# A change to a kernel

A Trainium2 kernel in raw Bass. Each change is traced through the code before it is run; then its result is given, and at the end why.

## The inputs

The reference program's inputs, by name, type and shape:

~~~text
x: float32 [8, 56, 128]
ctx_1024: float32 [8, 1500, 128]
itok_BxS_0_255: int32 [8, 56]
L0_xattn_Wq: float32 [128, 128]
L0_xattn_Wkv: float32 [16, 128]
L0_xattn_Wc: float32 [128, 128]
L0_ffn_scale: float32 [128]
L0_ffn_gate_w: float32 [16, 128]
L0_ffn_gate_b: float32 [16]
L0_ffn_mlp1_w: float32 [16, 256, 128]
L0_ffn_mlp1_b: float32 [16, 256]
L0_ffn_mlp2_w: float32 [16, 128, 128]
L0_ffn_mlp2_b: float32 [16, 128]
L1_xattn_Wqkv: float32 [4, 384, 128]
L1_xattn_bqkv: float32 [4, 384]
L1_xattn_Wo: float32 [4, 128, 128]
L1_xattn_bo: float32 [4, 128]
L1_xattn_Wq_c: float32 [4, 128, 128]
L1_xattn_Wkv_c: float32 [4, 256, 128]
L1_xattn_Wo_c: float32 [4, 128, 128]
L1_xattn_Wg: float32 [4, 512, 128]
L1_xattn_Wu: float32 [4, 512, 128]
L1_xattn_Wd: float32 [4, 128, 512]
L1_xattn_n1: float32 [4, 128]
L1_xattn_n2: float32 [4, 128]
L1_xattn_n3: float32 [4, 128]
L1_xattn_nf: float32 [128]
L1_ffn_w1: float32 [512, 128]
L1_ffn_b1: float32 [512]
L1_ffn_w2: float32 [128, 512]
L1_ffn_b2: float32 [128]
~~~

## The kernel

This version passes the check below. Parts that the changes do not touch are left out, as marked.

~~~python
from contextlib import ExitStack
import numpy as np
import concourse.bass as bass
from concourse import mybir
F32 = mybir.dt.float32
BF16 = mybir.dt.bfloat16
I32 = mybir.dt.int32
U32 = mybir.dt.uint32
ALU = mybir.AluOpType
ACT = mybir.ActivationFunctionType
AX = mybir.AxisListType
D = 128
B = 8
L = 56
T = B * L
H = 16
DH = D // H
GR = 4
HG = H // GR
S = 1500
NL = 4
E = 16
TOPK = 4
FF = 512
FC = FF // D
HV = 2 * DH
CO = HV + 1
NEAR = 32
LOOKBACK = 128
KC = 125
NK = S // KC
SB = 500
UNITS = 4
PB = 2 * L
SCALE = float(1.0 / np.sqrt(np.float32(DH)))
WARM_SQ = 6
WARM_NORM = 9
NEG = -1e30
MAGIC = 12582912.0
LIMIT = 7.0
ALPHA = 1.702
WQ, WQR, WK, WKR, WV, WO, WQC, WKC, WVC, WOC = (i * D for i in range(10))
WATT = 10 * D
WG, WU, WD = 0, FF, 2 * FF
WFFN = 3 * FF
BQ, BQR, BK, BKR, BV, BO, N1, N2, N3 = range(9)
NP_ = 9
NDVE = 16
V_SCALE, V_NF, V_B2 = 0, 1, 2
V_B1 = 3
V_SEL = V_B1 + FC
V_ROW = V_SEL + HG
V_BASE = V_ROW + 2
V_B1G = V_BASE + UNITS
V_B1L = V_B1G + E
V_HEAD = V_B1L + E
NV = V_HEAD + H
class Chain:
    def __init__(self, eng, sem, start=0):
        self.eng, self.sem, self.start, self.n = eng, sem, start, 0
    def __call__(self, ins):
        self.n += 1
        ins.then_inc(self.sem, 1)
        self.eng.wait_ge(self.sem, self.start + self.n)
    def mark(self, ins):
        self.n += 1
        ins.then_inc(self.sem, 1)
        return self.start + self.n
def build(nc, a, out):
    ctx = ExitStack()
    with ctx:
        def sb(name, shape, dt=F32):
            return ctx.enter_context(nc.sbuf_tensor(name, shape, dt))
        def sem(name):
            return ctx.enter_context(nc.semaphore(name))
        ctxT = sb("ctxT", [D, B * S])
        arena = [0]
        def carve(*shape):
            n = int(np.prod(shape))
            assert arena[0] + n <= B * S
            flat = ctxT[:, arena[0]:arena[0] + n]
            arena[0] += n
            if len(shape) == 1:
                return flat
            names = "abcde"[:len(shape)]
            return flat.rearrange("p (" + " ".join(names) + ") -> p " + " ".join(names),
                                  **{c: m for c, m in zip(names[1:], shape[1:])})
# ... lines 88 to 101 left out
        vec = sb("vec", [D, NV])
# ... lines 103 to 118 left out
        cz = sb("cz", [PB, 4, L])
# ... lines 120 to 131 left out
        VB = sb("VB", [PB, B, 2, 2, 2, HV + 1])
        O = sb("O", [PB, 2, 2, D])
# ... lines 134 to 136 left out
        P = sb("P", [PB, 2, 2, 8, L])
        PT = sb("PT", [PB, 2, 2, 4, PB])
# ... lines 139 to 156 left out
        RING = 4
# ... lines 158 to 172 left out
        def bf16(ap):
            return ap.bitcast(BF16)
# ... lines 175 to 178 left out
        rb = bf16(carve(T // 2)[0:96])
        xg, sg, l1, l2, vv, ww, zz = (carve(2, T) for _ in range(7))
        arena[0] = 0
        Q4c = carve(B, HG, L)
# ... lines 183 to 209 left out
        PS = ctx.enter_context(nc.psum_tensor("PS", [D, 8, 512], F32))
        names = """warm_ready d_x d_vec d_wa0 d_ctx0 d_ctx1 d_ctx2 d_ctx3 d_gw d_seg d_cs d_par d_wA d_wF d_wq d_b2e
        ln_done on_ready ot_done oc_part con_ready cot_done hd_ready near_ready d_segrow near_known far_step d_gx far_kv gk_ready gv_ready far_vt gV_ready gq_ready fs_ready fm_ready fe_ready ft_ready fpt_ready fo_ready fO_ready ff_ready dve_fb dve_fh dve_c ww_ready x_ready xbias_ready bo_ready d_near d_ew0 d_ew1 d_ew2 d_ew3 d_out g0 g1 g2 g3
        consts pool_own dve_a dve_b dve_l dve_d act_a act_b act_l act_d pool_b
        mean_ready xc_ready sq_ready ms_ready rstd_ready norm_ready
        qp_done qp_copied cand_scores rows_ready mem_turned memT_ready kv_done
# ... lines 216 to 218 left out
        gate_done route_ready gexp_in gexp_done route_turned rb_ready
        e_glr xg_ready sg_ready l1_ready l2_ready vv_ready zz_ready y_done b_done
        wq_ready wq_turned wqT_ready max_in max_turned s_one s_bcast yq_ready up_done relu_done hq_ready down_done out_scaled out_ready""".split()
        s = {n: sem(n) for n in names}
        ctx.enter_context(nc.allow_non_contiguous_dma(reason="small vectors"))
        block = ctx.enter_context(nc.Block())
        def colv(c, n=1, p=D):
            return vec[0:p, c:c + n]
        def heads3(ap):
            return ap.rearrange("p (b l) -> p b l", b=B)
        @block.sync
        def _(sp):
            sp.dma_start(xin[:, :], a["xT"]).then_inc(s["d_x"], 16)
            sp.dma_start(vec[:, :], a["vec"]).then_inc(s["d_vec"], 16)
            sp.dma_start(wa0[:, :], a["wa0"]).then_inc(s["d_wa0"], 16)
            for u in range(UNITS):
# ... lines 235 to 249 left out
            sp.dma_start(wF[:, :], a["wF"][:, 0:WFFN]).then_inc(s["d_wF"], 16)
            with sp.Fori(0, E // RING - 1) as i:
                for k in range(RING):
                    sp.wait_ge(s["y_done"], i * RING + (k + 1))
                    sp.dma_start(ew[:, k, :], a["ew"][:, bass.ds((i + 1) * (RING * 3 * D) + k * 3 * D, 3 * D)])\
                        .then_inc(s[f"d_ew{k}"], 16)
            sp.wait_ge(s["near_known"], 1)
            short = sp.value_load(near_i[0:1, 0:1], min_val=0, max_val=1)
            def contexts(l):
                with sp.If(short == 0):
                    with sp.Fori(0, B) as b:
                        sp.wait_ge(s["far_step"], l * (B + 1) + b + 1)
                        sp.dma_start(gx, a["ctxT"][:, bass.ds(b * S, S)]).then_inc(s["d_gx"], 16)
            with sp.Fori(0, NL - 1) as l:
                contexts(l)
                sp.wait_ge(s["woc_done"], l + 1)
                sp.dma_start(wA[:, :], a["wA"][:, bass.ds((l + 1) * WATT, WATT)]).then_inc(s["d_wA"], 16)
                sp.wait_ge(s["d_done"], l + 1)
                sp.dma_start(wF[:, :], a["wF"][:, bass.ds((l + 1) * WFFN, WFFN)]).then_inc(s["d_wF"], 16)
            contexts(NL - 1)
            sp.wait_ge(s["out_ready"], 1)
# ... lines 271 to 273 left out
        def _(pool):
            own = Chain(pool, s["pool_own"])
            pool.memset(onesD[:, :], 1.0 / D).then_inc(s["consts"], 1)
            pool.memset(eps[:, 0:1], 1e-5).then_inc(s["consts"], 1)
            pool.memset(eps[:, 1:2], 1e-6).then_inc(s["consts"], 1)
            pool.memset(ones1[:, :], 1.0).then_inc(s["consts"], 1)
            pool.memset(warm[:, :], 1.0).then_inc(s["warm_ready"], 1)
            own(pool.memset(ident[:, :], 0.0))
            pool.affine_select(out=ident[:, :], in_=ident[:, :], compare_op=ALU.not_equal, fill=1.0,
                               base=0, pattern=[[-1, D]], channel_multiplier=1).then_inc(s["consts"], 1)
            pool.wait_ge(s["consts"], 5)
            pool.tensor_copy(identb[:, :], ident[:, :]).then_inc(s["consts"], 1)
            pool.memset(qpT[:, T:T + 8], 0.0).then_inc(s["consts"], 1)
            pool.memset(Kz[:, :, :, :], 0.0).then_inc(s["consts"], 1)
            own(pool.memset(VB[:, :, :, :, :, :], 0.0))
            pool.wait_ge(s["d_vec"], 16)
            for gg in range(2):
                pool.tensor_copy(VB[:, :, :, :, gg, HV:CO].rearrange("p b g j c -> p (b g j) c"),
                                 vec[0:PB, V_ROW + gg:V_ROW + gg + 1].unsqueeze(1).broadcast_to([PB, 4 * B, 1]))\
                    .then_inc(s["consts"], 1)
            own(pool.memset(fold[:, :], 0.0))
            for k in range(2):
                pool.affine_select(out=fold[:, :], in_=fold[:, :], compare_op=ALU.not_equal, fill=1.0, base=-k * L,
                                   pattern=[[-1, L]], channel_multiplier=1).then_inc(s["consts"], 1)
                pool.wait_ge(s["consts"], 11 + k)
            for u in range(UNITS):
                pool.wait_ge(s["rows_ready"], u + 1)
                pool.indirect_dma_start(out=mem[:, u, :], out_offset=None, in_=a["ctx"],
                                        in_offset=bass.IndirectOffsetOnAxis(ap=rows[:, u:u + 1], axis=0))\
                    .then_inc(s[f"g{u}"], 16)
            for u in range(UNITS):
                pool.wait_ge(s[f"g{u}"], 16)
            own(pool.memset(sel[:, :, :], 0.0))
            own(pool.memset(rb[:, :], 0.0))
            for k in range(3):
                own(pool.affine_select(out=sel[32 * k:32 * k + E, :, :], in_=sel[32 * k:32 * k + E, :, :],
                                       compare_op=ALU.not_equal, fill=1.0, base=0,
                                       pattern=[[-1, E], [0, D]], channel_multiplier=1))
            own(pool.iota(eio[:, :], pattern=[[1, E]], base=0, channel_multiplier=0))
            pool.tensor_copy(eiof[:, :], eio[:, :]).then_inc(s["consts"], 1)
            own(pool.memset(causal[:, :, :], 0.0))
            own(pool.memset(Kc[:, :, :, :], 0.0))
            own(pool.memset(Vc[:, :, :, :, :], 0.0))
            for g in range(GR):
                own(pool.memset(Vc[32 * g:32 * g + 32, :, :, g, HV:CO], 1.0))
            own(pool.iota(frow[:, :], pattern=[[1, SB]], base=0, channel_multiplier=0,
                          allow_small_or_imprecise_dtypes=True))
            own(pool.iota(krow[:, :], pattern=[[1, NEAR]], base=0, channel_multiplier=0))
            pool.tensor_copy(krowf[:, :], krow[:, :]).then_inc(s["consts"], 1)
            own(pool.memset(cz[:, :, :], 0.0))
            own(pool.affine_select(out=cz[:, 0, :], in_=cz[:, 0, :], compare_op=ALU.is_ge, fill=NEG,
                                   base=0, pattern=[[-1, L]], channel_multiplier=1))
            own(pool.affine_select(out=cz[:, 1, :], in_=cz[:, 1, :], compare_op=ALU.is_ge, fill=NEG,
                                   base=-L, pattern=[[-1, L]], channel_multiplier=1))
            own(pool.tensor_scalar(cz[:, 2, :], cz[:, 1, :], vec[0:PB, V_ROW + 1:V_ROW + 2], None, ALU.mult))
            own(pool.tensor_tensor(cz[:, 3, :], cz[:, 0, :], cz[:, 2, :], ALU.add))
            pool.tensor_copy(causal[:, :, :], cz[:, 3, :].unsqueeze(1).broadcast_to([PB, 8, L]))\
                .then_inc(s["consts"], 1)
            def gate(e, k, first):
                if not first or k >= 2:
                    pool.wait_ge(s["zz_ready"], e - 1)
                pool.wait_ge(s["sg_ready"], e + 1)
                pool.tensor_tensor(vv[:, k % 2, :], xg[:, k % 2, :], sg[:, k % 2, :], ALU.mult)\
                    .then_inc(s["vv_ready"], 1)
            for k in range(RING):
                gate(k, k, True)
            with pool.Fori(1, E // RING) as i:
                for k in range(RING):
                    gate(i * RING + k, k, False)
            pool.wait_ge(s["d_near"], 16)
            pool.wait_ge(s["x_ready"], 2)
            pool.tensor_copy(near4[:, :, :, :], near[:, :, :].unsqueeze(2).broadcast_to([D, B, GR, NEAR]))\
                .then_inc(s["near_ready"], 1)
        @block.tensor
        def _(pe):
            def mm1(dst, w, x, start=True, stop=True):
                return nc.tensor.matmul(dst, w, x, start=start, stop=stop)
            def stay_warm(n):
                for _ in range(n):
                    mm1(PS[:, 5, 0:8 * L], identb[:, :], warm[:, :])
            def mean(i, src):
                mm1(PS[:, 6, 0:T], onesD[:, :], src).then_inc(s["mean_ready"], 1)
            def mean_square(i):
                stay_warm(WARM_SQ)
                pe.wait_ge(s["sq_ready"], i + 1)
                mm1(PS[:, 7, 0:T], onesD[:, :], sq[:, :]).then_inc(s["ms_ready"], 1)
                stay_warm(WARM_NORM)
            def attention(r, masked):
                def scores(u):
                    if u == 0:
                        pe.wait_ge(s["q4_ready"], r + 1)
                        pe.wait_ge(s["kz_ready"], r + 1)
                    if u >= 2:
                        pe.wait_ge(s["sub_done"], r * UNITS + (u - 1))
                    for k in range(2):
                        b, bank = 2 * u + k, 2 * (u % 2) + k
                        if masked:
                            mm1(PS[0:PB, bank, 0:8 * L], identb[0:PB, 0:PB],
                                causal[:, :, :].rearrange("p c l -> p (c l)"), stop=False)
                        for jp in range(2):
                            last = mm1(PS[0:PB, bank, jp * GR * L:(jp + 1) * GR * L],
                                       Q4[:, b, 2 * jp:2 * jp + 2, :].rearrange("p j l -> p (j l)"),
                                       Kz[:, b, :, :].rearrange("p g l -> p (g l)"),
                                       start=not masked, stop=not masked or jp == 1)
                    last.then_inc(s["s_ready"], 1)
                def turn(u):
                    pe.wait_ge(s["exp_done"], r * UNITS + (u + 1))
                    if u >= 1:
                        pe.wait_ge(s["pt_ready"], r * UNITS + u)
                    for k in range(2):
                        for jp in range(2):
                            for G in range(2):
                                src = P[:, u % 2, k, jp * GR + 2 * G:jp * GR + 2 * G + 2, :]
                                last = nc.tensor.transpose(PS[0:PB, 4 + k, (jp * 2 + G) * PB:(jp * 2 + G + 1) * PB],
                                                           src.rearrange("p g l -> p (g l)"), ident[0:PB, 0:PB])
                    last.then_inc(s["turned"], 1)
# ... lines 390 to 403 left out
                def turn_back(u):
                    pe.wait_ge(s["on_ready"], r * UNITS + (u + 1))
                    for k in range(2):
                        last = mm1(PS[:, 6 + u % 2, 300 + k * L:300 + (k + 1) * L], O[:, u % 2, k, :], fold[:, :])
                    last.then_inc(s["ot_done"], 1)
# ... lines 409 to 423 left out
                turn_back(3)
            pe.wait_ge(s["consts"], 6)
            pe.wait_ge(s["warm_ready"], 1)
            pe.wait_ge(s["d_x"], 16)
# ... lines 428 to 432 left out
            for u in range(UNITS):
                if u == 0:
                    pe.wait_ge(s["consts"], 7)
                    pe.wait_ge(s["qp_copied"], 1)
                pe.wait_ge(s[f"d_ctx{u}"], 16)
                if u >= 2:
                    pe.wait_ge(s["rows_ready"], u - 1)
                for c in range(3):
                    n = min(512, S - c * 512)
                    for k in range(2):
                        b = 2 * u + k
                        last = mm1(PS[64 * k:64 * k + 64, 3 * (u % 2) + c, 0:n], qpT[:, b * L:b * L + 64],
                                   ctxT[:, b * S + c * 512:b * S + c * 512 + n])
                last.then_inc(s["cand_scores"], 1)
            for u in range(UNITS):
                pe.wait_ge(s[f"g{u}"], 16)
                last = nc.tensor.transpose(PS[:, 6, u * D:(u + 1) * D], mem[:, u, :], ident[:, :])
            last.then_inc(s["mem_turned"], 1)
            pe.wait_ge(s["memT_ready"], 1)
            mm1(PS[:, 7, 0:T], wa0[:, D:2 * D], memD[:, :, 0, :]).then_inc(s["kv_done"], 1)
            pe.wait_ge(s["rows_ready"], UNITS)
            for b in range(B):
                last = mm1(PS[0:PB, 4 + b // 4, (b % 4) * D:(b % 4 + 1) * D], memD[:, b, :, :].rearrange("p k l -> p (k l)"),
                           wa0[:, 2 * D:3 * D])
            last.then_inc(s["kv_done"], 1)
            attention(0, False)
            pe.wait_ge(s["o_ready"], UNITS)
            mm1(PS[:, 0, 0:T], wa0[:, 3 * D:4 * D], o[:, :]).then_inc(s["wo_done"], 1)
            pe.wait_ge(s["x_ready"], 1)
            mean(1, x1[:, :])
            mean_square(1)
            mean_square(2)
            pe.wait_ge(s["norm_ready"], 3)
            pe.wait_ge(s["d_gw"], 32)
            for u in range(UNITS):
                last = mm1(PS[0:PB, 0, u * E:(u + 1) * E], h[:, u * PB:(u + 1) * PB], gw[:, :])
            last.then_inc(s["gate_done"], 1)
            pe.wait_ge(s["route_ready"], 1)
            for u in range(UNITS):
                last = nc.tensor.transpose(PS[0:E, 1, u * PB:(u + 1) * PB], ge[:, u, :], ident[0:PB, 0:PB])
            last.then_inc(s["route_turned"], 1)
            pe.wait_ge(s["rb_ready"], 1)
            pe.wait_ge(s["d_b2e"], 16)
            mm1(PS[:, 6, 0:T], b2e[:, :], routeT[:, :], stop=False)
            def expert_up(e, k, i, first):
                bank = 3 * (k % 2)
                pe.wait_ge(s[f"d_ew{k % RING}"], (i + 1) * 16)
                if not first or k >= 2:
                    pe.wait_ge(s["zz_ready"], e - 1)
                mm1(PS[:, bank, 0:T], ew[:, k % RING, 0:D], h[:, :])
                mm1(PS[:, bank + 1, 0:T], ew[:, k % RING, D:2 * D], h[:, :])
                mm1(PS[:, bank + 2, 0:T], sel[:, bass.ds(e, 1), :].rearrange("p e d -> p (e d)"), rb[:, :])\
                    .then_inc(s["e_glr"], 1)
            def expert_down(e, k, stop=False):
                pe.wait_ge(s["zz_ready"], e + 1)
                mm1(PS[:, 6, 0:T], ew[:, k, 2 * D:3 * D], zz[:, k % 2, :], start=False, stop=stop)\
                    .then_inc(s["y_done"], 1)
            expert_up(0, 0, 0, True)
            for k in range(RING):
                if k + 1 < RING:
                    expert_up(k + 1, k + 1, 0, True)
                else:
                    expert_up(RING, 0, 1, False)
                expert_down(k, k)
            with pe.Fori(1, E // RING - 1) as i:
                for k in range(RING):
                    if k + 1 < RING:
                        expert_up(i * RING + (k + 1), k + 1, i, False)
                    else:
                        expert_up(i * RING + RING, 0, i + 1, False)
                    expert_down(i * RING + k, k)
            for k in range(RING):
                e = E - RING + k
                if k + 1 < RING:
                    expert_up(e + 1, k + 1, E // RING - 1, False)
                expert_down(e, k, stop=e == E - 1)
            pe.wait_ge(s["x_ready"], 2)
            mean(2, x2[:, :])
            mean_square(3)
            pe.wait_ge(s["consts"], 15)
            pe.wait_ge(s["near_ready"], 1)
            pe.wait_ge(s["xbias_ready"], 1)
            pe.wait_ge(s["near_known"], 1)
            short = pe.value_load(near_i[0:1, 0:1], min_val=0, max_val=1)
            def cross_long(l):
                with pe.Fori(0, B) as b:
                    pe.wait_ge(s["far_step"], l * (B + 1) + b + 1)
                    lb = l * B + b
                    pe.wait_ge(s["d_gx"], (lb + 1) * 16)
                    for c in range(3):
                        mm1(PS[:, c, 0:SB], wA[:, WKC:WKC + D], gx[:, c * SB:(c + 1) * SB])
# ... lines 524 to 529 left out
                    last.then_inc(s["far_vt"], 1)
                    with pe.Fori(0, H) as hh_:
                        t = lb * H + hh_
                        pe.wait_ge(s["gq_ready"], t + 1)
# ... lines 534 to 543 left out
                        for c in range(NK):
                            last = mm1(PS[0:L, 3, 0:DH], gPT[:, c, :], gV[:, c, bass.ds(hh_ * DH, DH)],
                                       start=c == 0, stop=c == NK - 1)
                        last.then_inc(s["fo_ready"], 1)
                    pe.wait_ge(s["fO_ready"], lb + 1)
                    mm1(PS[:, 4, 0:L], gOc, ident[0:L, 0:L]).then_inc(s["ff_ready"], 1)
            def cross_near(l):
                pe.wait_ge(s["q4c_ready"], l + 1)
                for u in range(UNITS):
                    mm1(PS[0:PB, u, :], identb[0:PB, 0:PB],
                        xbias[:, 2 * u:2 * u + 2, :].unsqueeze(2).broadcast_to([PB, 2, 2, GR * NEAR]), stop=False)
                    for k in range(2):
                        for jp in range(2):
                            b, col = 2 * u + k, (2 * k + jp) * GR * NEAR
                            last = mm1(PS[0:PB, u, col:col + GR * NEAR],
                                       Q4c[:, b, 2 * jp:2 * jp + 2, :].rearrange("p j l -> p (j l)"),
                                       Kc[:, b, :, :].rearrange("p g k -> p (g k)"),
                                       start=False, stop=k + jp == 2)
                    last.then_inc(s["cs_ready"], 1)
                def turn_near(u):
                    pe.wait_ge(s["cexp_done"], l * UNITS + (u + 1))
                    if u >= 2:
                        pe.wait_ge(s["cpt_ready"], l * UNITS + (u - 1))
                    for c in range(4):
                        last = nc.tensor.transpose(PS[:, 4 + u % 2, c * PB:(c + 1) * PB],
                                                   Pc[:, u, GR * c:GR * c + GR, :].rearrange("p g k -> p (g k)"),
                                                   ident[0:PB, 0:PB])
                    last.then_inc(s["cturned"], 1)
                def values_near(u):
                    pe.wait_ge(s["cpt_ready"], l * UNITS + (u + 1))
                    if u >= 2:
                        pe.wait_ge(s["oc_part"], l * UNITS + (u - 1))
                    for k in range(2):
                        for jp in range(2):
                            at = (k * 2 * GR + jp) * CO
                            last = mm1(PS[0:PB, 6 + u % 2, at - jp * CO:at - jp * CO + 8 * CO]
                                       .rearrange("p (g j c) -> p g j c", g=GR, j=2)[:, :, jp, :],
                                       PTc[:, u, 2 * k + jp, :], Vc[:, 2 * u + k, jp, :, :])
                    last.then_inc(s["cpv_done"], 1)
                def turn_back_near(u):
                    pe.wait_ge(s["con_ready"], l * UNITS + (u + 1))
                    for k in range(2):
                        last = mm1(PS[:, 6 + u % 2, 300 + k * L:300 + (k + 1) * L], O[:, u % 2, k, :], fold[:, :])
                    last.then_inc(s["cot_done"], 1)
# ... lines 588 to 598 left out
                turn_back_near(3)
            with pe.Fori(0, NL) as l:
                mean_square(l * 3 + 4)
                pe.wait_ge(s["norm_ready"], l * 3 + 5)
# ... lines 603 to 619 left out
                pe.wait_ge(s["bo_ready"], l + 1)
                attention(l + 1, True)
                pe.wait_ge(s["o_ready"], (l + 1) * UNITS + UNITS)
                mm1(PS[:, 0, 0:T], wA[:, WO:WO + D], o[:, :]).then_inc(s["wo_done"], 1)
                mean_square(l * 3 + 5)
                pe.wait_ge(s["norm_ready"], l * 3 + 6)
                mm1(PS[:, 1, 0:T], wA[:, WQC:WQC + D], h[:, :]).then_inc(s["qc_done"], 1)
                with pe.If(short == 1):
                    cross_near(l)
                with pe.If(short == 0):
                    cross_long(l)
                pe.wait_ge(s["oc_ready"], l + 1)
# ... lines 632 to 635 left out
                def ffn_up(c):
                    if c >= 2:
                        pe.wait_ge(s["m_ready"], l * FC + (c - 1))
                    bank = 2 * (c % 2)
                    mm1(PS[:, bank, 0:T], wF[:, WG + c * D:WG + (c + 1) * D], h[:, :]).then_inc(s["g_done"], 1)
                    mm1(PS[:, bank + 1, 0:T], wF[:, WU + c * D:WU + (c + 1) * D], h[:, :]).then_inc(s["u_done"], 1)
                def ffn_down(c):
                    pe.wait_ge(s["m_ready"], l * FC + (c + 1))
                    return mm1(PS[:, 4, 0:T], wF[:, WD + c * D:WD + (c + 1) * D], mm[:, c, :],
                               start=c == 0, stop=c == FC - 1)
# ... lines 646 to 665 left out
            def largest(i):
                pe.wait_ge(s["max_in"], i + 1)
                nc.tensor.transpose(PS[0:1, 5, 0:D], s11[:, 0:1], ident[:, :]).then_inc(s["max_turned"], 1)
                pe.wait_ge(s["s_one"], i + 1)
                mm1(PS[:, 4, 0:1], ones1[:, :], s11[0:1, 2:3]).then_inc(s["s_bcast"], 1)
# ... lines 671 to 681 left out
        def _(act):
            def fn(dst, src, f, **kw):
                return nc.scalar.activation(dst, src, f, **kw)
            def norm(i, src, e):
                fn(sq[:, :], src, ACT.Square).then_inc(s["sq_ready"], 1)
                act.wait_ge(s["ms_ready"], i + 1)
                fn(rs[:, :], PS[:, 7, 0:T], ACT.Ln, bias=eps[:, e:e + 1]).then_inc(s["ln_done"], 1)
                act.wait_ge(s["ln_done"], i + 1)
                fn(rs[:, :], rs[:, :], ACT.Exp, scale=-0.5).then_inc(s["rstd_ready"], 1)
            def values_out(r):
                v = PS[0:PB, 4:6, :].rearrange("p k (b c) -> p (k b) c", c=D)
                for gg in range(2):
                    last = fn(VB[:, :, :, :, gg, 0:HV].rearrange("p b g j c -> p (b g) j c"),
                              v.rearrange("p b (g h c) -> p (b g) h c", g=2, h=4)[:, :, 2 * gg:2 * gg + 2, :],
                              ACT.Copy, scale=vec[0:PB, V_ROW + gg:V_ROW + gg + 1])
                last.then_inc(s["vb_ready"], 1)
            def keys_out(src):
                for g in range(GR):
                    last = fn(Kz[32 * g:32 * g + 32, :, g, :], heads3(src[32 * g:32 * g + 32]), ACT.Copy)
                last.then_inc(s["kz_ready"], 1)
            def attention(r):
                def exps(u):
                    act.wait_ge(s["sub_done"], r * UNITS + (u + 1))
                    v = P[:, u % 2, :, :, :].rearrange("p k c l -> p (k c l)")
                    fn(v, v, ACT.Exp, scale=SCALE).then_inc(s["exp_done"], 1)
                def evac(u):
                    act.wait_ge(s["turned"], r * UNITS + (u + 1))
                    if u >= 2:
                        act.wait_ge(s["pv_done"], r * UNITS + (u - 1))
                    fn(PT[:, u % 2, :, :, :].rearrange("p k c q -> p k (c q)"), PS[0:PB, 4:6, 0:4 * PB],
                       ACT.Copy).then_inc(s["pt_ready"], 1)
                def out_part(u):
                    act.wait_ge(s["ot_done"], r * UNITS + (u + 1))
                    fn(o[:, 2 * u * L:2 * (u + 1) * L], PS[:, 6 + u % 2, 300:300 + 2 * L], ACT.Copy)\
                        .then_inc(s["o_ready"], 1)
# ... lines 717 to 728 left out
            act.preload_act_table_set("natural_log_exp_and_others")
            act.wait_ge(s["consts"], 6)
            act.wait_ge(s["xc_ready"], 1)
            norm(0, xc[:, :], 0)
# ... lines 733 to 735 left out
            fn(memD[:, :, :, :], PS[:, 6, :].rearrange("p (b l) -> p b l", b=B)[:, :, 0:L].unsqueeze(2)
               .broadcast_to([D, B, 2, L]), ACT.Copy).then_inc(s["memT_ready"], 1)
            act.wait_ge(s["consts"], 12)
            act.wait_ge(s["d_vec"], 16)
            act.wait_ge(s["kv_done"], 1)
# ... lines 741 to 749 left out
            fn(ge[:, :, :], ge[:, :, :], ACT.Exp).then_inc(s["gexp_done"], 1)
            def expert(e, k, first):
                bank = 3 * (k % 2)
                act.wait_ge(s["e_glr"], e + 1)
                if not first or k >= 2:
                    act.wait_ge(s["zz_ready"], e - 1)
                fn(l1[:, k % 2, :], PS[:, bank + 1, 0:T], ACT.Identity,
                   bias=vec[:, bass.ds(e + V_B1L, 1)]).then_inc(s["l1_ready"], 1)
                act.wait_ge(s["xg_ready"], e + 1)
                fn(sg[:, k % 2, :], xg[:, k % 2, :], ACT.Sigmoid, scale=ALPHA).then_inc(s["sg_ready"], 1)
            for k in range(RING):
                expert(k, k, True)
# ... lines 762 to 770 left out
                def exps_near(u):
                    act.wait_ge(s["csub_done"], l * UNITS + (u + 1))
                    v = Pc[:, u, :, :].rearrange("p c k -> p (c k)")
                    fn(v, v, ACT.Exp, scale=SCALE).then_inc(s["cexp_done"], 1)
                def evac_near(u):
                    act.wait_ge(s["cturned"], l * UNITS + (u + 1))
                    fn(PTc[:, u, :, :].rearrange("p c q -> p (c q)"), PS[:, 4 + u % 2, 0:4 * PB],
                       ACT.Copy).then_inc(s["cpt_ready"], 1)
                def out_part_near(u):
                    act.wait_ge(s["cot_done"], l * UNITS + (u + 1))
                    fn(o[:, 2 * u * L:2 * (u + 1) * L], PS[:, 6 + u % 2, 300:300 + 2 * L], ACT.Copy)\
                        .then_inc(s["oc_part"], 1)
# ... lines 783 to 810 left out
            with act.Fori(0, NL) as l:
# ... lines 812 to 835 left out
                norm(l * 3 + 5, xl[:, :], 1)
                with act.If(short == 1):
                    cross_near(l)
                with act.If(short == 0):
                    cross_long(l)
                act.wait_ge(s["x_ready"], l * 3 + 4)
# ... lines 842 to 857 left out
        def _(dve):
            v_ = nc.vector
            def layer_norm(i, k, src, dst):
                dve.wait_ge(s["mean_ready"], i + 1)
                v_.tensor_tensor(xc[:, :], src, PS[:, 6, 0:T], ALU.subtract).then_inc(s["xc_ready"], 1)
                dve.wait_ge(s["xc_ready"], i + 1)
                dve.wait_ge(s["rstd_ready"], k + 1)
                v_.tensor_tensor(dst, xc[:, :], rs[:, :], ALU.mult).then_inc(s["norm_ready"], 1)
            def rms_norm(k, src, w, dst):
                dve.wait_ge(s["rstd_ready"], k + 1)
                v_.scalar_tensor_tensor(dst, src, w, rs[:, :], ALU.mult, ALU.mult).then_inc(s["norm_ready"], 1)
            def queries_out(dst, src, ready):
                for j in range(HG):
                    last = v_.tensor_scalar(dst[:, :, j, :], heads3(src), colv(V_SEL + j), None, ALU.mult)
                last.then_inc(s[ready], 1)
            def normalise(u, own, done, n, back, ready):
                dve.wait_ge(s[done], n + (u + 1))
                v = PS[0:PB, 6 + u % 2, 0:16 * CO].rearrange("p (c x) -> p c x", x=CO)
                own(v_.reciprocal(rcp[:, u % 2, :].unsqueeze(2), v[:, :, HV:CO]))
                own(v_.tensor_tensor(wgt[:, u % 2, :, :], rcp[:, u % 2, :].unsqueeze(2).broadcast_to([PB, 16, 2]),
                                     vec[0:PB, V_ROW:V_ROW + 2].unsqueeze(1).broadcast_to([PB, 16, 2]), ALU.mult))
                if u >= 2:
                    dve.wait_ge(s[back], n + (u - 1))
                v_.tensor_tensor(O[:, u % 2, :, :].rearrange("p k (c j d) -> p (k c) j d", j=2, d=DH),
                                 v[:, :, 0:HV].rearrange("p c (j d) -> p c j d", j=2),
                                 wgt[:, u % 2, :, :].unsqueeze(3).broadcast_to([PB, 16, 2, DH]), ALU.mult)\
                    .then_inc(s[ready], 1)
            def attention(r, own):
                def softmax(u):
                    dve.wait_ge(s["s_ready"], r * UNITS + (u + 1))
                    src = PS[0:PB, 2 * (u % 2):2 * (u % 2) + 2, 0:8 * L].rearrange("p k (c l) -> p k c l", l=L)
                    m = mxs[:, u % 2, :].rearrange("p (k c) -> p k c", k=2)
                    own(v_.tensor_reduce(m, src, AX.X, ALU.max))
                    if u >= 2:
                        dve.wait_ge(s["turned"], r * UNITS + (u - 1))
                    v_.tensor_tensor(P[:, u % 2, :, :, :], src, m.unsqueeze(3).broadcast_to([PB, 2, 8, L]),
                                     ALU.subtract).then_inc(s["sub_done"], 1)
                def out(u):
                    normalise(u, own, "pv_done", r * UNITS, "ot_done", "on_ready")
# ... lines 897 to 917 left out
            dve.wait_ge(s["d_wq"], 32)
            v_.tensor_reduce(sw[:, 0:FC], w1n[:, :, :], AX.X, ALU.max, apply_absolute_value=True)
            own(v_.tensor_reduce(sw[:, FC:FC + 1], w2n[:, :], AX.X, ALU.max, apply_absolute_value=True))
            own(v_.tensor_scalar(sw[:, 0:5], sw[:, 0:5], 1e-8, 1.0 / 127.0, ALU.max, ALU.mult))
            own(v_.reciprocal(swi[:, 0:5], sw[:, 0:5]))
            for c in range(FC):
                v_.tensor_scalar(wt[:, 0, c * D:(c + 1) * D], w1n[:, c, :], swi[:, c:c + 1], MAGIC, ALU.mult, ALU.add)
            own(v_.tensor_scalar(wt[:, 1, :], w2n[:, :], swi[:, FC:FC + 1], MAGIC, ALU.mult, ALU.add))
            own(v_.tensor_scalar(wt[:, :, :], wt[:, :, :], -MAGIC, -128.0, ALU.add, ALU.max))
            v_.tensor_scalar(wqb[:, :, :], wt[:, :, :], 127.0, None, ALU.min).then_inc(s["wq_ready"], 1)
            attention(0, own)
            dve.wait_ge(s["wo_done"], 1)
            v_.tensor_tensor(x1[:, :], xin[:, :], PS[:, 0, 0:T], ALU.add).then_inc(s["x_ready"], 1)
            layer_norm(1, 1, x1[:, :], xh[:, :])
            dve.wait_ge(s["norm_ready"], 2)
            rms_norm(2, xh[:, :], colv(V_SCALE), h[:, :])
            dve.wait_ge(s["gate_done"], 1)
            dve.wait_ge(s["d_gw"], 32)
            own(v_.tensor_tensor(gl[:, :, :], PS[0:PB, 0, 0:UNITS * E].rearrange("p (u e) -> p u e", e=E),
                                 gb[:, :].unsqueeze(1).broadcast_to([PB, UNITS, E]), ALU.add))
            for u in range(UNITS):
                v = v_.max(gm8[:, u, :], gl[:, u, :])
            own(v)
            for u in range(UNITS):
                v = v_.max_index(gi8[:, u, :], gm8[:, u, :], gl[:, u, :])
            own(v)
            dve.wait_ge(s["consts"], 13)
            own(v_.tensor_copy(gif[:, :, :], gi8[:, :, 0:TOPK]))
            v_.tensor_tensor(ge[:, :, :], gl[:, :, :], gm8[:, :, 0:1].broadcast_to([PB, UNITS, E]), ALU.subtract)\
                .then_inc(s["gexp_in"], 1)
            own(v_.tensor_tensor(eq[:, :, :, :],
                                 eiof[:, :].unsqueeze(1).unsqueeze(3).broadcast_to([PB, UNITS, E, TOPK]),
                                 gif[:, :, :].unsqueeze(2).broadcast_to([PB, UNITS, E, TOPK]), ALU.is_equal))
            own(v_.tensor_reduce(gl[:, :, :], eq[:, :, :, :], AX.X, ALU.add))
            dve.wait_ge(s["gexp_done"], 1)
            own(v_.tensor_tensor(gl[:, :, :], gl[:, :, :], ge[:, :, :], ALU.mult))
            own(v_.tensor_reduce(gsum[:, :], gl[:, :, :], AX.X, ALU.add))
            own(v_.reciprocal(gsum[:, :], gsum[:, :]))
            v_.tensor_tensor(ge[:, :, :], gl[:, :, :], gsum[:, :].unsqueeze(2).broadcast_to([PB, UNITS, E]),
                             ALU.mult).then_inc(s["route_ready"], 1)
            dve.wait_ge(s["route_turned"], 1)
            ps = PS[0:E, 1, 0:T]
            own(v_.tensor_copy(rb[0:E, :], ps))
            own(v_.tensor_tensor(rpart[:, 0, :], ps, rb[0:E, :], ALU.subtract))
            v_.tensor_copy(routeT[:, :], ps)
            v_.tensor_copy(rb[32:32 + E, :], rpart[:, 0, :])
            own(v_.tensor_copy(rmid[:, :], rpart[:, 0, :]))
            own(v_.tensor_tensor(rpart[:, 1, :], rpart[:, 0, :], rmid[:, :], ALU.subtract))
            v_.tensor_copy(rb[64:64 + E, :], rpart[:, 1, :]).then_inc(s["rb_ready"], 1)
            def gate_in(e, k):
                dve.wait_ge(s["e_glr"], e + 1)
                v_.tensor_scalar(xg[:, k % 2, :], PS[:, 3 * (k % 2), 0:T], vec[:, bass.ds(e + V_B1G, 1)], LIMIT,
                                 ALU.add, ALU.min).then_inc(s["xg_ready"], 1)
            def combine(e, k, first):
                dve.wait_ge(s["l1_ready"], e + 1)
                v_.tensor_scalar(l2[:, k % 2, :], l1[:, k % 2, :], LIMIT, LIMIT, ALU.max, ALU.min)\
                    .then_inc(s["l2_ready"], 1)
                dve.wait_ge(s["l2_ready"], e + 1)
                dve.wait_ge(s["vv_ready"], e + 1)
                v_.scalar_tensor_tensor(ww[:, k % 2, :], l2[:, k % 2, :], 1.0, vv[:, k % 2, :], ALU.add, ALU.mult)\
                    .then_inc(s["ww_ready"], 1)
                dve.wait_ge(s["ww_ready"], e + 1)
                if not first or k >= 2:
                    dve.wait_ge(s["y_done"], e - 1)
                v_.tensor_tensor(zz[:, k % 2, :], ww[:, k % 2, :], PS[:, 3 * (k % 2) + 2, 0:T], ALU.mult)\
                    .then_inc(s["zz_ready"], 1)
            gate_in(0, 0)
            for k in range(RING):
                gate_in(k + 1, k + 1)
                combine(k, k, True)
            with dve.Fori(1, E // RING - 1) as i:
                for k in range(RING):
                    gate_in(i * RING + (k + 1), k + 1)
                    combine(i * RING + k, k, False)
            for k in range(RING):
                e = E - RING + k
                if k + 1 < RING:
                    gate_in(e + 1, k + 1)
                combine(e, k, False)
            own(v_.tensor_tensor(x2[:, :], x1[:, :], xh[:, :], ALU.add))
            dve.wait_ge(s["y_done"], E)
            v_.tensor_tensor(x2[:, :], x2[:, :], PS[:, 6, 0:T], ALU.add).then_inc(s["x_ready"], 1)
            layer_norm(2, 3, x2[:, :], xl[:, :])
            dve.wait_ge(s["d_seg"], 16)
            dve.wait_ge(s["consts"], 14)
            own(v_.tensor_copy(segf[:, 0, :], seg[:, :]))
            own(v_.tensor_scalar(segf[:, 1, :], segf[:, 0, :], -float(LOOKBACK), None, ALU.add))
            for b in range(B):
                v_.tensor_scalar(xm[:, 0, :], krowf[:, :], segf[:, 0, b:b + 1], NEG, ALU.is_gt, ALU.mult)
                own(v_.tensor_scalar(xm[:, 1, :], krowf[:, :], segf[:, 1, b:b + 1], NEG, ALU.is_le, ALU.mult))
                last = v_.tensor_tensor(xbias[:, b, :].rearrange("p (g k) -> p g k", g=GR),
                                        xm[:, 0, :].unsqueeze(1).broadcast_to([PB, GR, NEAR]),
                                        xm[:, 1, :].unsqueeze(1).broadcast_to([PB, GR, NEAR]), ALU.add)
                own(last)
            v_.tensor_copy(cz[:, 0, 0:B], segf[:, 0, :]).then_inc(s["xbias_ready"], 1)
            dve.wait_ge(s["d_par"], 16)
            dve.wait_ge(s["d_cs"], 16)
            dve.wait_ge(s["d_segrow"], 16)
            own(v_.tensor_copy(segrf[:, :], segrow[:, :]))
            own(v_.tensor_reduce(lim[:, 0:1], segrf[:, :], AX.X, ALU.max))
            own(v_.tensor_reduce(lim[:, 1:2], segrf[:, :], AX.X, ALU.min))
            own(v_.tensor_scalar(lim[:, 2:3], lim[:, 0:1], NEAR - 0.5, None, ALU.is_lt))
            own(v_.tensor_scalar(lim[:, 3:4], lim[:, 1:2], 0.0, lim[:, 2:3], ALU.is_ge, ALU.mult))
            v_.tensor_copy(near_i[:, :], lim[:, 3:4]).then_inc(s["near_known"], 1)
            dve.wait_ge(s["near_known"], 1)
            short = dve.value_load(near_i[0:1, 0:1], min_val=0, max_val=1)
            def cross_near(l):
                own_c = Chain(dve, s["dve_c"], l * (3 * UNITS))
                dve.wait_ge(s["qc_done"], l + 1)
                queries_out(Q4c, PS[:, 1, 0:T], "q4c_ready")
                def softmax(u):
                    dve.wait_ge(s["cs_ready"], l * UNITS + (u + 1))
                    src = PS[0:PB, u, :].rearrange("p (c k) -> p c k", k=NEAR)
                    own_c(v_.tensor_reduce(mxs[:, u % 2, :], src, AX.X, ALU.max))
                    v_.tensor_tensor(Pc[:, u, :, :], src, mxs[:, u % 2, :].unsqueeze(2).broadcast_to([PB, 16, NEAR]),
                                     ALU.subtract).then_inc(s["csub_done"], 1)
                def out(u):
                    normalise(u, own_c, "cpv_done", l * UNITS, "cot_done", "con_ready")
                softmax(0)
                softmax(1)
                softmax(2)
                out(0)
                softmax(3)
                out(1)
                out(2)
                out(3)
                dve.wait_ge(s["oc_part"], l * UNITS + UNITS)
                v_.tensor_copy(tq[:, 1, 0:1], o[:, 0:1]).then_inc(s["oc_ready"], 1)
            def cross_long(l):
                dve.wait_ge(s["qc_done"], l + 1)
                v_.tensor_copy(tq[:, 0, :], PS[:, 1, 0:T]).then_inc(s["far_step"], 1)
                with dve.Fori(0, B) as b:
                    lb = l * B + b
                    fb = Chain(dve, s["dve_fb"], lb * 7)
                    dve.wait_ge(s["far_step"], l * (B + 1) + b + 1)
                    fb(v_.tensor_copy(gq, tq[:, 0, bass.ds(b * L, L)]))
                    for k in range(3):
                        fb(v_.tensor_scalar(gi[:, k * SB:(k + 1) * SB], frow[:, :], float(k * SB), None, ALU.add))
                    fb(v_.tensor_scalar(gb_, gi, segf[0:L, 0, bass.ds(b, 1)], NEG, ALU.is_gt, ALU.mult))
                    fb(v_.tensor_scalar(gi, gi, segf[0:L, 1, bass.ds(b, 1)], NEG, ALU.is_le, ALU.mult))
                    fb(v_.tensor_tensor(gb_, gb_, gi, ALU.add))
                    dve.wait_ge(s["far_kv"], lb + 1)
                    v_.tensor_copy(gk.rearrange("p (c n) -> p c n", c=3), PS[:, 0:3, 0:SB]).then_inc(s["gk_ready"], 1)
                    with dve.Fori(0, H) as hh_:
                        t = lb * H + hh_
                        fh = Chain(dve, s["dve_fh"], t * 4)
                        dve.wait_ge(s["gk_ready"], lb + 1)
                        v_.tensor_scalar(gqz, gq, vec[:, bass.ds(hh_ + V_HEAD, 1)], None, ALU.mult)\
                            .then_inc(s["gq_ready"], 1)
                        dve.wait_ge(s["fs_ready"], t + 1)
# ... lines 1068 to 1072 left out
                        fh(v_.reciprocal(fmx[:, 0:1], fmx[:, 2:3]))
                        fh(v_.tensor_scalar(gO[:, bass.ds(hh_ * DH, DH)], PS[0:L, 3, 0:DH], fmx[:, 0:1], None,
                                            ALU.mult))
                    v_.tensor_copy(gOc, gO).then_inc(s["fO_ready"], 1)
                    dve.wait_ge(s["ff_ready"], lb + 1)
                    v_.tensor_copy(o[:, bass.ds(b * L, L)], PS[:, 4, 0:L]).then_inc(s["far_step"], 1)
                dve.wait_ge(s["far_step"], l * (B + 1) + (B + 1))
                v_.tensor_copy(tq[:, 1, 0:1], o[:, 0:1]).then_inc(s["oc_ready"], 1)
            with dve.Fori(0, NL) as l:
                own = Chain(dve, s["dve_l"], l * NDVE)
                own(v_.tensor_copy(pl[:, :], par[:, bass.ds(l, 1), :].rearrange("p l n -> p (l n)")))
                dve.wait_ge(s["norm_ready"], l * 3 + 4)
                dve.wait_ge(s["x_ready"], l * 3 + 2)
                rms_norm(l * 3 + 4, xl[:, :], pl[:, N1:N1 + 1], h[:, :])
                for i, (t, b1, b2) in enumerate(((tq, BQ, BQR), (tk, BK, BKR))):
                    dve.wait_ge(s["proj_done"], l * 5 + (2 * i + 1))
                    v_.scalar_tensor_tensor(t[:, 0, :], PS[:, 2 * i, 0:T], pl[:, b1:b1 + 1], cs[:, 0, :],
                                            ALU.add, ALU.mult)
                    dve.wait_ge(s["proj_done"], l * 5 + (2 * i + 2))
                    own(v_.scalar_tensor_tensor(t[:, 1, :], PS[:, 2 * i + 1, 0:T], pl[:, b2:b2 + 1], cs[:, 1, :],
                                                ALU.add, ALU.mult))
                    add = v_.tensor_tensor(qk[:, i, :], t[:, 0, :], t[:, 1, :], ALU.add)
                    if i == 1:
# ... lines 1096 to 1107 left out
                rms_norm(l * 3 + 5, xl[:, :], pl[:, N2:N2 + 1], h[:, :])
                with dve.If(short == 1):
                    cross_near(l)
                with dve.If(short == 0):
                    cross_long(l)
                dve.wait_ge(s["woc_done"], l + 1)
# ... lines 1114 to 1116 left out
                for c in range(FC):
                    dve.wait_ge(s["silu_done"], l * FC + (c + 1))
                    dve.wait_ge(s["u_done"], l * FC + (c + 1))
                    v_.tensor_tensor(mm[:, c, :], sl[:, c, :], PS[:, 2 * (c % 2) + 1, 0:T], ALU.mult)\
                        .then_inc(s["m_ready"], 1)
                dve.wait_ge(s["d_done"], l + 1)
# ... lines 1123 to 1136 left out
            def scale_of(i, c):
                dve.wait_ge(s["max_turned"], i + 1)
                own(v_.tensor_reduce(s11[0:1, 1:2], PS[0:1, 5, 0:D], AX.X, ALU.max))
                v_.tensor_scalar(s11[0:1, 2:3], s11[0:1, 1:2], 1e-8, 1.0 / 255.0, ALU.max, ALU.mult)\
                    .then_inc(s["s_one"], 1)
                dve.wait_ge(s["s_bcast"], i + 1)
                own(v_.tensor_copy(s11[:, c:c + 1], PS[:, 4, 0:1]))
                own(v_.reciprocal(s11[:, c + 1:c + 2], s11[:, c:c + 1]))
            def bias_of(c0, n, src, sc):
                own(v_.tensor_scalar(ss[:, c0:c0 + n], sw[:, c0:c0 + n], s11[:, sc:sc + 1], None, ALU.mult))
                own(v_.reciprocal(swi[:, c0:c0 + n], ss[:, c0:c0 + n]))
                own(v_.tensor_tensor(bq[:, c0:c0 + n], src, swi[:, c0:c0 + n], ALU.mult))
                own(v_.tensor_scalar(bq[:, c0:c0 + n], bq[:, c0:c0 + n], MAGIC, -MAGIC, ALU.add, ALU.add))
                own(v_.tensor_tensor(bq[:, c0:c0 + n], bq[:, c0:c0 + n], ss[:, c0:c0 + n], ALU.mult))
            v_.tensor_reduce(s11[:, 0:1], yt[:, :], AX.X, ALU.max).then_inc(s["max_in"], 1)
            scale_of(0, 3)
            own(v_.tensor_scalar(sq2[:, :], yt[:, :], s11[:, 4:5], MAGIC, ALU.mult, ALU.add))
            own(v_.tensor_scalar(sq2[:, :], sq2[:, :], -MAGIC, 0.0, ALU.add, ALU.max))
            own(v_.tensor_scalar(yq[:, :], sq2[:, :], 255.0, None, ALU.min))
# ... lines 1156 to 1170 left out
def kernel(**inputs):
# ... lines 1172 to 1181 left out
    arr["wa0"] = np.concatenate([g["L0_xattn_Wq"].T, np.tile(wkv[:DH], (H, 1)).T, np.tile(wkv[DH:], (H, 1)).T,
                                 g["L0_xattn_Wc"].T], axis=1)
    arr["gw"] = g["L0_ffn_gate_w"].T
    arr["gb"] = np.tile(g["L0_ffn_gate_b"][None], (PB, 1))
# ... lines 1186 to 1190 left out
    arr["seg"] = np.tile(seg.T, (2, 1)).astype(np.int32)
# ... lines 1192 to 1200 left out
    arr["cs"] = np.stack([np.tile(cos, (1, B)), np.tile(sin, (1, B))], axis=1).astype(f32)
# ... lines 1202 to 1224 left out
    for name, v in arr.items():
        v = np.ascontiguousarray(v)
        feed[f"in_{name}"] = v
        aps[name] = nc.dram_tensor(f"in_{name}", v.shape, mybir.dt.from_np(v.dtype), kind="ExternalInput").ap()
    out = nc.dram_tensor("out_0", (D, T), F32, kind="ExternalOutput").ap()
# ... lines 1230 to 1233 left out
~~~

## The check

Each version is built for the chip and then run in the instruction-level simulator with its race detector on. The run must end, and the outputs must be finite and agree with the reference within bounds. A version can fail by a data race, a semaphore race, a deadlock, NaN or inf, wrong values, a read of memory that it has not written, or a refusal by the build. The simulator fills memory that was never written with NaN and refuses most reads of bytes that still belong to an earlier tile.

## Change 1, to the kernel above

~~~diff
--- before.py
+++ after.py
@@ -329,17 +329,6 @@
             own(pool.tensor_tensor(cz[:, 3, :], cz[:, 0, :], cz[:, 2, :], ALU.add))
             pool.tensor_copy(causal[:, :, :], cz[:, 3, :].unsqueeze(1).broadcast_to([PB, 8, L]))\
                 .then_inc(s["consts"], 1)
-            def gate(e, k, first):
-                if not first or k >= 2:
-                    pool.wait_ge(s["zz_ready"], e - 1)
-                pool.wait_ge(s["sg_ready"], e + 1)
-                pool.tensor_tensor(vv[:, k % 2, :], xg[:, k % 2, :], sg[:, k % 2, :], ALU.mult)\
-                    .then_inc(s["vv_ready"], 1)
-            for k in range(RING):
-                gate(k, k, True)
-            with pool.Fori(1, E // RING) as i:
-                for k in range(RING):
-                    gate(i * RING + k, k, False)
             pool.wait_ge(s["d_near"], 16)
             pool.wait_ge(s["x_ready"], 2)
             pool.tensor_copy(near4[:, :, :, :], near[:, :, :].unsqueeze(2).broadcast_to([D, B, GR, NEAR]))\
@@ -478,7 +467,7 @@
                 bank = 3 * (k % 2)
                 pe.wait_ge(s[f"d_ew{k % RING}"], (i + 1) * 16)
                 if not first or k >= 2:
-                    pe.wait_ge(s["zz_ready"], e - 1)
+                    pe.wait_ge(s["ww_ready"], e - 1)
                 mm1(PS[:, bank, 0:T], ew[:, k % RING, 0:D], h[:, :])
                 mm1(PS[:, bank + 1, 0:T], ew[:, k % RING, D:2 * D], h[:, :])
                 mm1(PS[:, bank + 2, 0:T], sel[:, bass.ds(e, 1), :].rearrange("p e d -> p (e d)"), rb[:, :])\
@@ -964,42 +953,37 @@
             own(v_.tensor_copy(rmid[:, :], rpart[:, 0, :]))
             own(v_.tensor_tensor(rpart[:, 1, :], rpart[:, 0, :], rmid[:, :], ALU.subtract))
             v_.tensor_copy(rb[64:64 + E, :], rpart[:, 1, :]).then_inc(s["rb_ready"], 1)
-            def gate_in(e, k):
+            def expert(e, k, first):
+                bank = 3 * (k % 2)
                 dve.wait_ge(s["e_glr"], e + 1)
-                v_.tensor_scalar(xg[:, k % 2, :], PS[:, 3 * (k % 2), 0:T], vec[:, bass.ds(e + V_B1G, 1)], LIMIT,
+                v_.tensor_scalar(xg[:, k % 2, :], PS[:, bank, 0:T], vec[:, bass.ds(e + V_B1G, 1)], LIMIT,
                                  ALU.add, ALU.min).then_inc(s["xg_ready"], 1)
-            def combine(e, k, first):
                 dve.wait_ge(s["l1_ready"], e + 1)
                 v_.tensor_scalar(l2[:, k % 2, :], l1[:, k % 2, :], LIMIT, LIMIT, ALU.max, ALU.min)\
                     .then_inc(s["l2_ready"], 1)
                 dve.wait_ge(s["l2_ready"], e + 1)
+                v_.scalar_tensor_tensor(ww[:, k % 2, :], l2[:, k % 2, :], 1.0, PS[:, bank + 2, 0:T],
+                                        ALU.add, ALU.mult).then_inc(s["ww_ready"], 1)
+                dve.wait_ge(s["sg_ready"], e + 1)
+                v_.tensor_tensor(vv[:, k % 2, :], xg[:, k % 2, :], sg[:, k % 2, :], ALU.mult)\
+                    .then_inc(s["vv_ready"], 1)
+                dve.wait_ge(s["ww_ready"], e + 1)
                 dve.wait_ge(s["vv_ready"], e + 1)
-                v_.scalar_tensor_tensor(ww[:, k % 2, :], l2[:, k % 2, :], 1.0, vv[:, k % 2, :], ALU.add, ALU.mult)\
-                    .then_inc(s["ww_ready"], 1)
-                dve.wait_ge(s["ww_ready"], e + 1)
                 if not first or k >= 2:
                     dve.wait_ge(s["y_done"], e - 1)
-                v_.tensor_tensor(zz[:, k % 2, :], ww[:, k % 2, :], PS[:, 3 * (k % 2) + 2, 0:T], ALU.mult)\
+                v_.tensor_tensor(zz[:, k % 2, :], ww[:, k % 2, :], vv[:, k % 2, :], ALU.mult)\
                     .then_inc(s["zz_ready"], 1)
-            gate_in(0, 0)
             for k in range(RING):
-                gate_in(k + 1, k + 1)
-                combine(k, k, True)
-            with dve.Fori(1, E // RING - 1) as i:
+                expert(k, k, True)
+            with dve.Fori(1, E // RING) as i:
                 for k in range(RING):
-                    gate_in(i * RING + (k + 1), k + 1)
-                    combine(i * RING + k, k, False)
-            for k in range(RING):
-                e = E - RING + k
-                if k + 1 < RING:
-                    gate_in(e + 1, k + 1)
-                combine(e, k, False)
+                    expert(i * RING + k, k, False)
             own(v_.tensor_tensor(x2[:, :], x1[:, :], xh[:, :], ALU.add))
             dve.wait_ge(s["y_done"], E)
             v_.tensor_tensor(x2[:, :], x2[:, :], PS[:, 6, 0:T], ALU.add).then_inc(s["x_ready"], 1)
             layer_norm(2, 3, x2[:, :], xl[:, :])
             dve.wait_ge(s["d_seg"], 16)
-            dve.wait_ge(s["consts"], 14)
+            dve.wait_ge(s["consts"], 15)
             own(v_.tensor_copy(segf[:, 0, :], seg[:, :]))
             own(v_.tensor_scalar(segf[:, 1, :], segf[:, 0, :], -float(LOOKBACK), None, ALU.add))
             for b in range(B):
~~~

### Trace

1. Diff, hunk by hunk.
 - Pool: `gate` and its 16 calls go. These waited on `zz_ready` and `sg_ready`, read `xg` and `sg`, wrote `vv`, and incremented `vv_ready`.
 - PE `expert_up`: the bank-reuse wait moves from `zz_ready >= e-1` to `ww_ready >= e-1`. Banks 0-2 or 3-5.
 - DVE: `gate_in` and `combine` merge into `expert(e, k, first)`. `ww` now reads `PS[:, bank + 2]`, `vv` is computed on DVE, and `zz` is `ww * vv` from SBUF. The one-ahead schedule becomes a plain loop: 4 trips plus `Fori(1, 4)` by 4.
 - DVE: the wait before `segf` goes from `consts >= 14` to `>= 15`.

2. Counts. DVE `expert` runs for e = 0..3, then i = 1..3 with 4 each, so e = 4..15: 16 experts. Each gives one increment to `xg_ready`, `l2_ready`, `ww_ready`, `vv_ready` and `zz_ready`. Every wait uses `e + 1` or `e - 1` against totals of 16. `vv_ready` now has increments from DVE alone and `ww_ready` still from DVE alone, so no wait can be met by a foreign increment.

3. Values. Before: `zz = ((l2+1)*vv)*route`. After: `ww = (l2+1)*route`, then `zz = ww*vv`, with `vv = xg*sg`. This is the same product, associated differently, in finite fp32. An unselected expert has route 0, so `ww` is 0 and `zz` is 0. The line with `LIMIT, LIMIT, ALU.max, ALU.min` is unchanged and means the same in both versions.

4. Does DVE read its own results before they land? The Trainium skill's VectorE page warns that a DVE read-after-write with no semaphore can be stale.
 - `ww` reads `l2` after `dve.wait_ge(s["l2_ready"], e + 1)`.
 - `vv` reads `xg` and `sg` after `sg_ready >= e+1`; ACT increments that only after its own `xg_ready >= e+1`, so `xg` has landed too.
 - `zz` reads `ww` and `vv` after waits on both at `e + 1`.
 - `ww` reads bank+2, written by the matmul that carries `e_glr`; DVE waited for `e + 1` at the top.
 All four reads are covered.

5. Overwrites of the two-slot buffers, expert e against e-2.
 - `xg`: readers are `sg(e-2)` on ACT and `vv(e-2)` on DVE. DVE waited on `sg_ready` and `vv_ready` at e-1 inside expert e-2.
 - `l1` and `sg`: ACT waits `zz_ready >= e-1` before `l1`. `zz(e-2)` follows the waits for `l2`, `ww` and `vv` of e-2, so every reader is done.
 - `l2`: its reader `ww(e-2)` was waited on.
 - `ww` and `vv`: their reader is `zz(e-2)`. DVE has waited `l1_ready >= e+1` first, and ACT gave that only after `zz_ready >= e-1`.
 - `zz`: its reader is `expert_down(e-2)`; DVE waits `y_done >= e-1` unless e is 0 or 1.
 For e = 2: `zz_ready >= 1` on ACT, `y_done >= 1` on DVE. For e = 15: 14 and 14. Each count covers experts 0..e-2.

6. PSUM reuse under the weaker PE wait. Can `expert_up(e)` overwrite a bank that is still being read? Its readers are `xg(e-2)` (bank), `l1(e-2)` (bank+1), and now `ww(e-2)` (bank+2).
 - `ww_ready >= e-1` covers `ww(e-2)`, and through `l2` also `l1(e-2)`. `xg(e-2)` has no semaphore of its own on that path.
 - PE order settles it: up(0), up(1), down(0), up(2), down(1), up(3). `expert_down(0)` waits `zz_ready >= 1` ahead of up(2). In general down(e-2) waits `zz_ready >= e-1` before up(e) is reached, and `zz(e-2)` follows `vv`, which follows `sg`, which follows `xg`.
 - So the old condition still holds in PE program order, and the new wait adds nothing that can be missed. At e = 4: `ww_ready >= 3` after down(2) waited `zz_ready >= 3`. At e = 15: 14 both ways.
 Neighbouring experts use opposite bank triples, so DVE and ACT on e-1 do not share a bank with up(e). Bank 6 is touched only by PE until `y_done >= E`.

7. Deadlock? Dropping the look-ahead means DVE does `xg(e+1)` after `zz(e)`.
 - e = 0: PE up(0) -> DVE xg, ACT l1; DVE l2, ww; ACT sg after xg; DVE vv, zz; PE down(0), since up(1) needs no bank wait.
 - e = 2: up(2) needs `ww_ready >= 1`, already met; `zz(2)` needs `y_done >= 1` from down(0), issued before up(2).
 - e = 15: up(15) is issued before down(14); down(14) waits for `zz(14)`, which needs `y_done >= 13` from down(12), earlier in PE order. Then `zz(15)` needs down(13), also earlier.
 ACT's `l1(e)` needs `zz(e-2)`, before anything DVE waits on in expert e. No cycle. Weight refills still follow `y_done`, which is unchanged. The ACT trips past e = 3 are in left-out lines and are not touched.

8. What else did Pool's `vv_ready` order? It told DVE that everything Pool issued before the gates was done, including the `causal` copy and the `cz` work. DVE later writes `cz[:, 0, 0:B]`. `consts` by hand: 4 memsets and `ident` 5, `identb` 6, `qpT` 7, `Kz` 8, `VB` 10, `fold` 12, `eiof` 13, `krowf` 14, `causal` 15. At 14 the `cz` chain would still be open against that DVE write; the diff now waits for 15, which comes after every Pool access to `cz`. `frow` and `krowf` lie below 15 too.

9. `Kc` and `Vc` memsets against later writers: the lines that fill them are partly left out. In print, PE waits `consts >= 15` and `near_ready >= 1` before the cross-attention section, and Pool gives `near_ready` last.

10. Could Pool now run ahead and write `near4` into memory the experts use? The cross buffers are carved again from offset 0, and the placement of `near4` is left out. Its copy still waits `x_ready >= 2`; that is the `x2` add after `y_done >= 16`, which follows all `zz` writes, DVE and ACT work, and PE reads. Running early stops at that wait, so aliasing is harmless.

11. Legality. The new `ww` has one PSUM tensor input and one SBUF input, within the VectorE limit of one PSUM tensor input that the Trainium skill's PSUM page gives. `vv` and `zz` take two SBUF inputs, both from partition 0, so the quadrant hang cannot arise. Every output is SBUF.

12. Weighing. No fault is found. The riskiest new access is PE's write of bank+2 for e against `ww(e-2)`, closed by `pe.wait_ge(s["ww_ready"], e - 1)` and by the earlier `expert_down` wait. Next is DVE's write of `cz`, closed by `consts >= 15`. What remains is only the left-out ACT lines. The forecast is a pass.

Verdict before the run: it passes the check (chance of passing: 94 in 100).

### Result

The version passed the check.

## Why change 1 passed

A near version failed with a data race:

~~~text
RaceCondition: Single-core race (core 0)
WRITE(cz) without proper synchronization with prior op READ(cz) which is Pool instruction #47, but this WRITE is only synchronized with Pool instructions through #42.
Prior Instruction I-295 :  PL TensorTensor wait:S[pool_own]>=22 out=[dt.float32@cz_set+168:[[224, 112], [1, 56]]] in=[dt.float32@cz_set:[[224, 112], [1, 56]], dt.float32@cz_set+112:[[224, 112], [1, 56]]] op=AluOpType.add  update:S[pool_own]++1
Current Instruction I-2019 : DVE TensorCopy wait:S[dve_a]>=57 out=[dt.float32@cz_set:[[224, 112], [1, 8]]] in=[dt.float32@segf_set:[[16, 112], [1, 8]]]  update:S[xbias_ready]++1
~~~

From that version to this one:

~~~diff
--- before.py
+++ after.py
@@ -984,5 +984,5 @@
             layer_norm(2, 3, x2[:, :], xl[:, :])
             dve.wait_ge(s["d_seg"], 16)
-            dve.wait_ge(s["consts"], 14)
+            dve.wait_ge(s["consts"], 15)
             own(v_.tensor_copy(segf[:, 0, :], seg[:, :]))
             own(v_.tensor_scalar(segf[:, 1, :], segf[:, 0, :], -float(LOOKBACK), None, ALU.add))
~~~

The place most easily broken is the scratch tensor `cz`, which the edited expert code never names. Pool builds the causal mask in `cz`, and DVE later overwrites a corner of it with `v_.tensor_copy(cz[:, 0, 0:B], segf[:, 0, :])`.

In the kernel before the change, DVE's `combine` waited for `vv_ready`, which Pool incremented in `gate`, issued after the `causal` copy. That wait kept Pool's `cz` work ahead of the DVE write. Moving the gate product to DVE makes `vv_ready` a DVE semaphore, so the order is gone.

With `consts >= 14`, DVE knows only that the `krowf` copy is done; the `cz` chain follows it in Pool's program. The message shows this: the write is "only synchronized with Pool instructions through #42", while #47 is the add `cz[:, 3, :] = cz[:, 0, :] + cz[:, 2, :]`, which reads `cz[:, 0, :]`. The add is the fifth Pool instruction after #42: memset, two `affine_select`, `tensor_scalar`, the add.

`dve.wait_ge(s["consts"], 15)` waits for the `causal` copy. Pool issues that after `own(...)` has waited for the add, so every Pool access to `cz` is complete. The rule comes from the code and the message: a cross-engine overwrite needs a wait covering the last access.

On a chip. No chip run of this version is shown, and a pass in the simulator leaves that open.

The trace in hindsight. The forecast was right. Step 8 decided it: the recount of `consts` gives 14 at `krowf` and 15 at `causal`, and the near version's message confirms the danger. Step 6 closes PE's bank reuse through `expert_down(e-2)`, which waits `zz_ready >= e-1` before up(e).

Step 7 holds at "up(15) is issued before down(14); down(14) waits for `zz(14)`, which needs `y_done >= 13` from down(12)": `zz(14)` waits `y_done >= e - 1`, which is 13, met by down(12), so that part stands. 

Steps 7 and 9 lean on left-out ACT trips and on unseen `Kc` and `Vc` writers; step 10 leaves the placement of `near4` open. The pass settles these for the simulator.

To carry over. When work moves off an engine and its semaphore is then incremented elsewhere, list what the old wait also ordered, such as earlier scratch use on that engine, and check that a remaining wait covers the last such access.
